# A change to a kernel

A Trainium2 kernel in raw Bass. Each change is traced through the code before it is run; then its result is given, and at the end why.

## The inputs

From the reference program:

~~~python
kernel_name = 'mk_perceiver_d1_seqx_r2_09b28c'
~~~

The reference program's inputs, by name, type and shape:

~~~text
x: float32 [8, 128, 512]
ctx_1024: float32 [8, 2048, 512]
L0_xattn_Wq: float32 [512, 512]
L0_xattn_Wk: float32 [512, 512]
L0_xattn_Wv: float32 [512, 512]
L0_xattn_Wo: float32 [512, 512]
L0_xattn_bo: float32 [512]
L0_attn_wq: float32 [512, 1024]
L0_attn_wk_down: float32 [512, 64]
L0_attn_wv_down: float32 [512, 64]
L0_attn_wk_up: float32 [32, 128]
L0_attn_wv_up: float32 [32, 128]
L0_attn_wo: float32 [1024, 512]
L0_ffn_Wg: float32 [512, 8]
L0_ffn_Wu: float32 [8, 512, 1024]
L0_ffn_Wd: float32 [8, 1024, 512]
L0_ffn_W1: float32 [512, 1024]
L0_ffn_W2: float32 [1024, 512]
~~~

## The kernel

This version passes the check below. Parts that the changes do not touch are left out, as marked.

~~~python
from contextlib import ExitStack
import concourse.bass as bass
from concourse import mybir
F32 = mybir.dt.float32
F32R = mybir.dt.float32r
U32 = mybir.dt.uint32
ALU = mybir.AluOpType
ACT = mybir.ActivationFunctionType
AX_X = mybir.AxisListType.X
P = 128
EPS = 1e-5
B, T, D = 8, 128, 512
# ... lines 13 to 16 left out
E, F = 8, 1024
MAX_TILES = B * T // P + (2 * B * T - E) // P + E
DC = D // P
# ... lines 20 to 25 left out
AHEAD = 1
CH = 8
def weight_chunk(up, down, i):
    if i < DC:
        return up[:, i, :]
    return down[:, 2 * (i - DC):2 * (i - DC) + 2, :].rearrange("p f n -> p (f n)")
def weight_source(up_ap, down_ap, i):
    if i < DC:
        return up_ap[i * P:(i + 1) * P, :]
    return down_ap[2 * (i - DC) * P:2 * (i - DC + 1) * P, :].rearrange("(f p) n -> p f n", p=P)
def raw_chunk(raw_u, raw_d, i):
    if i < DC:
        return raw_u[:, i, :]
    return raw_d[:, 2 * (i - DC):2 * (i - DC) + 2, :]
def cross_attention(nc, x_ap, ctx_ap, wq_ap, wk_ap, wv_ap, q_dram, o_dram, rows_dram):
    with ExitStack() as ctx:
        def sb(name, shape, dt):
            return ctx.enter_context(nc.sbuf_tensor(name, shape, dt))
        def sem(name):
            return ctx.enter_context(nc.semaphore(name))
        wk = sb("wk", [P, 2, DC, D], F32R)
        wv = sb("wv", [P, 2, DC, D], F32R)
# ... lines 48 to 51 left out
        vt = sb("vt", [P, MT, D], F32)
        qa = sb("qa", [P, XH, T], F32R)
        qb = sb("qb", [P, XH, T], F32R)
# ... lines 55 to 58 left out
        one = sb("one", [P, 1], F32)
        zero = sb("zero", [P, D], F32)
# ... lines 61 to 70 left out
        x_all = probs[:, :, :].rearrange("p a (b d) -> p (a b) d", d=D)
# ... lines 72 to 94 left out
        raw_in = [sem("raw_in0"), sem("raw_in1")]
        hi_done = sem("hi_done")
# ... lines 97 to 117 left out
        HT = HB * T
# ... lines 119 to 124 left out
        def _(sp):
            sp.dma_start(x_all[:, 0:HB], x_ap[0:HB].rearrange("b t d -> t b d")).then_inc(x_in[0], 16)
            sp.dma_start(wq, wq_ap.rearrange("(c p) n -> p c n", p=P)).then_inc(wq_in, 16)
            for n in range(NW):
                w_ap, c = (wk_ap, wv_ap)[n // 2], 2 * (n % 2)
                if n >= 2:
                    sp.wait_ge(split_done, n - 1)
                sp.dma_start(stage[:, n % 2], w_ap[c * P:(c + 2) * P, :].rearrange("(c p) n -> p c n", p=P)) \
                    .then_inc(raw_in[n % 2], 16)
            sp.wait_ge(zero_ok, 1)
            for n in range(B * T // P, MAX_TILES + 2):
                sp.dma_start(rows_dram[n], zero[:, :]).then_inc(zeroed, 16)
            with sp.Fori(0, B) as b:
                for k in range(LB):
                    sp.wait_ge(split_done, b * LB + (NW + k - 1))
                    sp.dma_start(stage[:, k % 2],
                                 ctx_ap[bass.ds(b, 1), k // 2, :, 2 * (k % 2):2 * (k % 2) + 2, :]
                                 .rearrange("o p c m -> (o p) c m")).then_inc(raw_in[k % 2], 16)
            sp.wait_ge(zeroed, 16 * (MAX_TILES + 2 - B * T // P))
        @block.gpsimd
        def _(pool):
            for count in (s_done, exp_done, pT_even, pT_odd, r_copied, on_done, o_stored):
                pool.sem_inc(count, AHEAD)
            pool.memset(zero[:, :], 0.0).then_inc(zero_ok, 1)
            pool.memset(one[:, :], 1.0).then_inc(ident_ok, 1)
# ... lines 150 to 152 left out
            pool.affine_select(out=ident[:, :], in_=ident[:, :], compare_op=ALU.not_equal, fill=1.0, base=0,
                               pattern=[[-1, P]], channel_multiplier=1).then_inc(ident_ok, 1)
            pool.wait_ge(ident_ok, 4)
            def split(hi, lo, slot, loads, before):
                pool.wait_ge(raw_in[slot], loads)
                nc.gpsimd.tensor_tensor(hi, stage[:, slot], one[:, 0:1].unsqueeze(2).broadcast_to([P, 2, QT]),
                                        ALU.mult).then_inc(hi_done, 1)
                pool.wait_ge(hi_done, before + 1)
                nc.gpsimd.tensor_tensor(lo, stage[:, slot], hi, ALU.subtract).then_inc(split_done, 1)
# ... lines 162 to 169 left out
            with pool.Fori(0, B) as b:
# ... lines 171 to 177 left out
        def _(pe):
# ... lines 179 to 203 left out
            with pe.Fori(0, B) as b:
                def scores(h):
                    for j in range(4):
                        if h == 0:
                            pe.wait_ge(k_lo, b * (NQ * PAIRS) + ((NQ - 1) * PAIRS + j + 1))
                        else:
                            pe.wait_ge(exp_done, AHEAD + b * (2 * XH) + (2 * (h - 1) + j // 2 + 1))
# ... lines 211 to 215 left out
                pe.wait_ge(exp_done, AHEAD + b * (2 * XH))
# ... lines 217 to 235 left out
                def transposes(h):
                    e = h % 2
                    for j in range(4):
                        if j % 2 == 0:
                            pe.wait_ge(exp_done, AHEAD + b * (2 * XH) + (2 * h + j // 2 + 1))
# ... lines 241 to 243 left out
                        elif n == 2:
                            pe.wait_ge(r_copied, b + AHEAD)
                        else:
                            h3, j3 = (n - 3) // 4, (n - 3) % 4
                            pe.wait_ge((pT_even, pT_odd)[h3 % 2], AHEAD + b * MT + (4 * (h3 // 2) + j3 + 1))
# ... lines 249 to 252 left out
                def values(p, part):
                    if p == 0 and part == 0:
                        pe.wait_ge(on_done, AHEAD + b)
                        pe.wait_ge(v_copied, (b + 1) * MT)
                    pe.wait_ge(pT_even, AHEAD + b * MT + (4 * p + 2 * (part + 1)))
                    pe.wait_ge(pT_odd, AHEAD + b * MT + (4 * p + 2 * (part + 1)))
# ... lines 259 to 284 left out
        def _(act):
            act.dma_start(x_all[:, HB:B], x_ap[HB:B].rearrange("b t d -> t b d")).then_inc(x_in[1], 16)
            act.sem_inc(proj_done, 2 * GQ)
# ... lines 288 to 299 left out
            with act.Fori(0, B) as b:
                act.wait_ge(s_done, AHEAD + b * (2 * XH))
                for w, dst in enumerate((qa, qb)):
                    d = dst[:, :, :].bitcast(F32).rearrange("p (h e) t -> p h e t", e=2)
                    for e in range(2):
                        for to in range(2):
                            act.dma_start(d[to * XD:(to + 1) * XD, :, e, :],
                                          q_dram[w, :, e * XD:(e + 1) * XD, bass.ds(b * T, T)]
# ... lines 308 to 336 left out
                act.wait_ge(on_done, AHEAD + b + 1)
                act.dma_start(o_dram[bass.ds(b, 1)].rearrange("o p h t -> (o p) h t"), on[:, :, :]) \
                    .then_inc(o_stored, 16)
            act.wait_ge(o_stored, AHEAD + 16 * B)
        @block.vector
        def _(dve):
            for half in range(2):
# ... lines 344 to 352 left out
                nc.vector.tensor_scalar(rstd[:, half * HB:(half + 1) * HB], mv[:, half * HB:(half + 1) * HB, 1], EPS,
                                        None, ALU.add).then_inc(bn_done, 1)
            for n in range(B):
                if n % HB == 0:
                    dve.wait_ge(rstd_done, n // HB + 1)
                nc.vector.tensor_scalar(x_all[:, n, :], x_all[:, n, :], mv[:, n, 0:1], rstd[:, n:n + 1],
                                        ALU.subtract, ALU.mult).then_inc(xn_done, 1)
# ... lines 360 to 364 left out
            for half in range(2):
                for i in range(HB):
# ... lines 367 to 370 left out
                    nc.vector.tensor_copy(xnT[:, :, i * T:(i + 1) * T], ps_t[:, n % 2, :, :]).then_inc(xT_copied, 1)
                for p in range(PAIRS):
                    q_low(half * PAIRS + p)
            with dve.Fori(0, B) as b:
# ... lines 375 to 382 left out
                def maxes(h):
                    for j in range(2):
                        dve.wait_ge(s_done, AHEAD + b * (2 * XH) + (2 * h + j + 1))
# ... lines 386 to 388 left out
                    nc.vector.tensor_scalar(nmax[:, h:h + 1], smax[:, h, 0:1], smax[:, h, 1:2], -X_SCALE,
                                            ALU.max, ALU.mult).then_inc(nmax_done, 1)
# ... lines 391 to 398 left out
                dve.wait_ge(exp_done, AHEAD + (b + 1) * (2 * XH))
                nc.vector.tensor_tensor(rtot[:, :], rsum[:, :, 0], rsum[:, :, 1], ALU.add).then_inc(sum_done, 1)
# ... lines 401 to 405 left out
                dve.wait_ge(o_stored, AHEAD + b * 16)
                dve.wait_ge(r_done, b + 1)
                nc.vector.tensor_copy(on[:, :, :], ps_r).then_inc(r_copied, 1)
                dve.wait_ge(r_copied, b + (AHEAD + 1))
                nc.vector.tensor_tensor(on[:, :, :], ps_o[:, :, :], on[:, :, :], ALU.mult).then_inc(on_done, 1)
def self_attention(nc, x_ap, bo_ap, wxo_ap, wq_ap, wkd_ap, wvd_ap, wku_ap, wvu_ap, wo_ap, wg_ap, up_ap, down_ap,
                   o_dram, rows_dram, x2, xn3, logits, raw_u, raw_d, hu, hd, raw_in, hi_done, one):
    with ExitStack() as ctx:
        def sb(name, shape, dt=F32):
            return ctx.enter_context(nc.sbuf_tensor(name, shape, dt))
        def sem(name):
            return ctx.enter_context(nc.semaphore(name))
        HB = B // 2
        RL = REP * LAT
        wxo = sb("wxo", [P, PAIRS, D])
        wq = sb("wq2", [P, DC, SH * SD])
        wo = sb("wo2", [P, SH, D])
# ... lines 423 to 427 left out
        wqlT = sb("wqlT", [P, SKV, D])
        wql = sb("wql", [P, DC, SKV, RL])
        wol = sb("wol", [P, SKV, D])
        wg = sb("wg", [P, DC, E])
        bo = sb("bo", [P, D])
# ... lines 433 to 437 left out
        hold = sb("hold", [P, 1])
        o_in = sb("o_in", [P, B, PAIRS, P])
        xnT = sb("xnT", [P, B, DC, T])
        qlT = sb("qlT", [P, SKV, B * T])
        vl = sb("vl", [P, B, SKV * LAT])
        sm = sb("sm", [P, 2, SKV, REP, T])
        pT = sb("pT2", [P, SKV, REP, T])
        uT = sb("uT", [P, SKV, T])
# ... lines 446 to 453 left out
        wqT = qlT[:, :, :].rearrange("p g (a n) -> p (g a) n", n=D)
# ... lines 455 to 513 left out
        def copy(ins, name):
            ins.then_inc(copied[PLACE[name][0]], 1)
# ... lines 516 to 522 left out
        consts = sem("consts")
# ... lines 524 to 540 left out
        def _(sp):
            sp.dma_start(wxo[:, :, :], wxo_ap.rearrange("(c p) n -> p c n", p=P)).then_inc(wxo_in, 16)
            sp.dma_start(bo[:, :], bo_ap.rearrange("(a n) -> a n", a=1).broadcast_to([P, D])).then_inc(bo_in, 16)
            for i, ap in enumerate((wku_ap, wvu_ap)):
                sp.dma_start(wup[:, i, :], ap).then_inc(wup_in, 16)
            sp.dma_start(wq[:, :, :], wq_ap.rearrange("(c p) n -> p c n", p=P)).then_inc(wq_in, 16)
            for w, ap in ((wkd, wkd_ap), (wvd, wvd_ap)):
                sp.dma_start(w[:, :, :], ap.rearrange("(c p) n -> p c n", p=P)).then_inc(wkv_in, 16)
            sp.dma_start(wo[:, :, :], wo_ap.rearrange("(c p) n -> p c n", p=P)).then_inc(wo_in, 16)
            sp.dma_start(wg[:, :, :], wg_ap.rearrange("(c p) n -> p c n", p=P)).then_inc(wg_in, 16)
            for i in range(CH):
                sp.dma_start(raw_chunk(raw_u, raw_d, i), weight_source(up_ap[0], down_ap[0], i)) \
                    .then_inc(raw_in[i], 16)
            sp.wait_ge(xn_done, 2 * B)
            sp.dma_start(rows_dram[0:B].rearrange("s t d -> t s d"), xn3[:, :, :]).then_inc(xn3_stored, 16)
            sp.wait_ge(xn3_stored, 16)
            for i in range(CH):
                sp.wait_ge(raw_in[i], 16)
        @block.gpsimd
        def _(pool):
            pool.memset(mhalf[:, :], -0.5).then_inc(consts, 1)
            pool.memset(ident[:, :], 0.0).then_inc(consts, 1)
            pool.memset(mask[:, :], 0.0).then_inc(consts, 1)
            pool.memset(one[:, :], 1.0).then_inc(one_set, 1)
            pool.wait_ge(consts, 3)
            pool.affine_select(out=ident[:, :], in_=ident[:, :], compare_op=ALU.not_equal, fill=1.0, base=0,
                               pattern=[[-1, P]], channel_multiplier=1).then_inc(consts, 1)
            pool.affine_select(out=mask[:, :], in_=mask[:, :], compare_op=ALU.is_ge, fill=-(2.0 ** 100), base=0,
                               pattern=[[-1, P]], channel_multiplier=1).then_inc(consts, 1)
            pool.wait_ge(bo_in, 16)
            pool.wait_ge(x_got, 16)
            for s in range(B):
                nc.gpsimd.tensor_tensor(x2[:, s, :], x2[:, s, :], bo[:, :], ALU.add).then_inc(xb_done, 1)
# ... lines 574 to 578 left out
            for s in range(B):
# ... lines 580 to 583 left out
                pool.wait_ge(raw_in[s], 16)
                nc.gpsimd.tensor_tensor(weight_chunk(hu, hd, s), weight_chunk(raw_u, raw_d, s),
                                        one[:, 0:1].broadcast_to([P, F]), ALU.mult).then_inc(hi_done, 1)
        @block.tensor
        def _(pe):
# ... lines 589 to 601 left out
            def turn_norm(name, s, wait):
                await_empty(pe, name)
                pe.wait_ge(xn_done, wait)
                transpose_all(name, [xn3[:, s, c * P:(c + 1) * P] for c in range(DC)])
# ... lines 606 to 656 left out
            def scores(s):
                half = s // HB
                for g in range(SKV):
# ... lines 660 to 665 left out
                    fill(nc.tensor.matmul(bank(name), qlT[:, g, s * T:(s + 1) * T], kl[:, s % HB, g, :],
                                          start=False, stop=True), name)
            def attend(s):
# ... lines 669 to 674 left out
                for g in range(SKV):
                    await_copied(pe, f"pT{s}{g}")
                    for r in range(REP):
                        mm = nc.tensor.matmul(bank(f"u{s}")[r * LAT:(r + 1) * LAT, g * T:(g + 1) * T],
# ... lines 679 to 685 left out
            def gate(s):
                await_empty(pe, f"lg{s}")
                await_copied(pe, f"x3T{s}")
                fill(accumulate(bank(f"lg{s}")[:, 0:E], [(x3T[:, s % 2, c, :], wg[:, c, :]) for c in range(DC)]),
# ... lines 690 to 693 left out
            pe.wait_ge(consts, 5)
# ... lines 695 to 747 left out
        def _(act):
# ... lines 749 to 758 left out
            def spread_keys(half, g):
                name = f"kl{half}{g}"
                await_filled(act, name)
                for r in range(REP):
                    rows = slice(r * LAT, (r + 1) * LAT)
                    ins = nc.scalar.activation(kl[rows, :, g, r * T:(r + 1) * T],
                                               bank(name)[rows, :].rearrange("p (s t) -> p s t", s=HB), ACT.Copy)
                copy(ins, name)
            def exps(s):
                par = s % 2
                for g in range(SKV):
                    act.wait_ge(nmx_done, s * SKV + (g + 1))
                    for r in range(REP):
                        ins = nc.scalar.activation(sm[:, par, g, r, :], bank(f"sc{s}{g}")[:, r * T:(r + 1) * T],
                                                   ACT.Exp, bias=nmx[:, par, g, r:r + 1], scale=S_SCALE,
                                                   accum_out=sums[:, par, g, r:r + 1])
                    copy(ins, f"sc{s}{g}")
            for n, (a, b) in enumerate(((0, 1), (1, 2), (2, B))):
                act.dma_start(o_in[:, a:b], o_dram[a:b].rearrange("s p h t -> p s h t")).then_inc(o_got[n], 16)
                if n == 0:
                    act.dma_start(x2[:, :, :], x_ap.rearrange("s t d -> t s d")).then_inc(x_got, 16)
            act.wait_ge(consts, 5)
# ... lines 781 to 805 left out
            for g in range(SKV):
                take(f"ql0{g}", qlT[:, g, 0:HB * T])
            exps(0)
            exps(1)
            for s in range(B):
# ... lines 811 to 813 left out
                if s == 2:
                    for g in range(SKV):
                        take(f"ql1{g}", qlT[:, g, HB * T:B * T])
# ... lines 817 to 826 left out
        def _(dve):
            steps = [0]
            def link(ins):
                steps[0] += 1
                ins.then_inc(dve_step, 1)
                dve.wait_ge(dve_step, steps[0])
# ... lines 833 to 842 left out
            def add(name, s):
                par = s % 2
                await_filled(dve, name)
                copy(nc.vector.tensor_tensor(x2[:, s, :], bank(name), x2[:, s, :], ALU.add), name)
                await_copied(dve, name)
                nc.vector.memset(hold[:, :], 0.0)
                link(nc.vector.bn_stats(stats[:, par, :], x2[:, s, :]))
                nc.vector.memset(hold[:, :], 0.0)
                link(nc.vector.bn_aggr(mv[:, par, :], stats[:, par, :]))
                nc.vector.tensor_scalar(rstd[:, par, :], mv[:, par, 1:2], EPS, None, ALU.add).then_inc(var_done, 1)
            def norm(s, n):
                par = s % 2
                dve.wait_ge(rstd_done, n + 1)
                nc.vector.tensor_scalar(xn3[:, s, :], x2[:, s, :], mv[:, par, 0:1], rstd[:, par, :], ALU.subtract,
                                        ALU.mult).then_inc(xn_done, 1)
            def maxes(s):
                par = s % 2
                for g in range(SKV):
                    await_filled(dve, f"sc{s}{g}")
                    link(nc.vector.tensor_reduce(mx[:, par, g, :], bank(f"sc{s}{g}")
                                                 .rearrange("p (r t) -> p r t", r=REP), AX_X, ALU.max))
                    nc.vector.tensor_scalar(nmx[:, par, g, :], mx[:, par, g, :], -S_SCALE, None, ALU.mult) \
                        .then_inc(nmx_done, 1)
            def normalise(s):
                par = s % 2
                for g in range(SKV):
                    await_copied(dve, f"sc{s}{g}")
                    link(nc.vector.reciprocal(inv[:, par, g, :], sums[:, par, g, :]))
                    t = sm[:, par, g]
                    nc.vector.tensor_tensor(t, t, inv[:, par, g, :].unsqueeze(2).broadcast_to([P, REP, T]),
                                            ALU.mult).then_inc(p_done, 1)
            for s in range(B):
                dve.wait_ge(xb_done, s + 1)
                add(f"out{s}", s)
                if s:
                    norm(s - 1, s - 1)
            norm(B - 1, B - 1)
            maxes(0)
            maxes(1)
            normalise(0)
            for s in range(B):
                take(f"pT{s}1", pT[:, 1])
                take(f"u{s}", uT[:, :, :])
                if s + 1 < B:
                    normalise(s + 1)
                add(f"wo{s}", s)
                if s == 2:
                    norm(s, B + s)
                if s + 2 < B:
                    maxes(s + 2)
                if s != 2:
                    norm(s, B + s)
                if s >= HB:
                    await_filled(dve, f"lg{s - HB}")
                    copy(nc.vector.tensor_copy(logits[:, s - HB, :], bank(f"lg{s - HB}")[:, 0:E]), f"lg{s - HB}")
# ... lines 898 to 904 stand in the diff
        def sem(name):
            return ctx.enter_context(nc.semaphore(name))
        FC = F // P
        NT = B * T // P
        NH = F // 512
        hu = [hu0, sb("hu1", [P, DC, F], F32R)]
        hd = [hd0, sb("hd1", [P, FC, D], F32R)]
        lu = [sb(f"lu{i}", [P, DC, F], F32R) for i in range(2)]
        ld = [sb(f"ld{i}", [P, FC, D], F32R) for i in range(2)]
        ident = sb("ident3", [P, P])
        before = sb("before", [P, P])
        ones = sb("ones3", [P, P])
        row = sb("row", [P, D])
        rowT_h = sb("rowT_h", [P, DC, P], F32R)
        rowT_l = sb("rowT_l", [P, DC, P], F32R)
        g = sb("g", [P, NH, 512])
# ... lines 921 to 928 stand in the diff
        lmax = sb("lmax", [P, NT])
        den = sb("den", [P, NT])
        rden = sb("rden3", [P, NT])
        top = sb("top", [P, NT, 8])
        index = sb("index", [P, NT, 8], U32)
        index_f = sb("index_f", [P, NT, 2])
        weight = sb("weight", [P, NT, 2])
        hit = sb("hit", [P, 2, NT, E])
        both = sb("both", [P, NT, E])
        rank = sb("rank", [P, NT, E])
        earlier = sb("earlier", [P, NT + 1, E])
        full = sb("full", [P, E, NT - 1])
        n_tiles = sb("n_tiles", [P, E])
        first = sb("first", [P, E + 1])
        first_i = sb("first_i", [P, E + 1], U32)
        slot = sb("slot", [P, 2, NT])
        slot_i = sb("slot_i", [P, 2, NT], U32)
        up_ps = ctx.enter_context(nc.psum_tensor("up_ps", [P, NH, 512], F32))
        gT_ps = ctx.enter_context(nc.psum_tensor("gT_ps", [P, NH, 4, P], F32))
        down_ps = ctx.enter_context(nc.psum_tensor("down_ps", [P, D], F32))
        rowT_ps = ctx.enter_context(nc.psum_tensor("rowT_ps", [P, DC, P], F32))
        rank_ps = ctx.enter_context(nc.psum_tensor("rank_ps", [P, NT, E], F32, ))
        total_ps = ctx.enter_context(nc.psum_tensor("total_ps", [P, 512], F32))
        consts = sem("consts3")
        route = sem("route")
        e_done = sem("e_done")
        hits_done = sem("hits_done")
        counted = sem("counted")
        slots_done = sem("slots_done")
        firsts_done = sem("firsts_done")
        rows_sent = sem("rows_sent")
        row_in = sem("row_in")
        rowT_done = sem("rowT_done")
        rowTh_done = sem("rowTh_done")
        rowTl_done = sem("rowTl_done")
        up_done = sem("up_done")
        gelu_done = sem("gelu_done")
        gT_done = sem("gT_done")
        gTh_done = sem("gTh_done")
        gTl_done = sem("gTl_done")
# ... lines 969 to 977 stand in the diff
            lo = eng.value_load(first_i[0:1, bass.ds(e, 1)], min_val=NT, max_val=MAX_TILES)
            hi = eng.value_load(first_i[0:1, bass.ds(e + 1, 1)], min_val=NT + 1, max_val=MAX_TILES)
            return lo, hi
        @block.sync
        def _(sp):
            def load_raw(s):
                for i in range(CH):
# ... lines 985 to 1017 stand in the diff
                    pool.indirect_dma_start(
# ... lines 1019 to 1038 stand in the diff
                pe.wait_ge(row_in, n * 16 + 16)
                pe.wait_ge(rowTh_done, n + AHEAD)
                pe.wait_ge(rowTl_done, n + AHEAD)
                for c in range(DC):
                    mm = nc.tensor.transpose(rowT_ps[:, c, :], row[:, c * P:(c + 1) * P], ident[:, :])
                mm.then_inc(rowT_done, 1)
            def turn_hidden(t, n):
                pe.wait_ge(gelu_done, t * 2 + (n + 1))
                pe.wait_ge(gTl_done, t * 2 + (n + 2 * AHEAD - 1))
                for i in range(4):
                    mm = nc.tensor.transpose(gT_ps[:, n, i, :], g[:, n, i * P:(i + 1) * P], ident[:, :])
                mm.then_inc(gT_done, 1)
            def tile(t, par, chunks):
                wu, wd, ru, rd = hu[par], hd[par], lu[par], ld[par]
                pe.wait_ge(hi_done, chunks + DC)
                for n in range(NH):
                    cols = slice(n * 512, (n + 1) * 512)
                    if n == 0:
                        pe.wait_ge(rowTh_done, t + (AHEAD + 1))
                    for c in range(DC):
                        nc.tensor.matmul(up_ps[:, n, :], rowT_h[:, c, :], wu[:, c, cols], start=(c == 0), stop=False)
                    if n == 0:
                        pe.wait_ge(rowTl_done, t + (AHEAD + 1))
                    for c in range(DC):
                        nc.tensor.matmul(up_ps[:, n, :], rowT_l[:, c, :], wu[:, c, cols], start=False, stop=False)
                for n in range(NH):
                    cols = slice(n * 512, (n + 1) * 512)
                    for c in range(DC):
                        if n == 0:
                            pe.wait_ge(lo_done, chunks + (c + 1))
                        mm = nc.tensor.matmul(up_ps[:, n, :], rowT_h[:, c, :], ru[:, c, cols], start=False,
                                              stop=(c == DC - 1))
                    mm.then_inc(up_done, 1)
                turn_hidden(t, 0)
                turn(t + 1)
                turn_hidden(t, 1)
                pe.wait_ge(hi_done, chunks + CH)
                pe.wait_ge(y_copied, t + AHEAD)
                for f in range(FC):
                    if f % 4 == 0:
                        pe.wait_ge(gTh_done, t * 2 + (f // 4 + 1))
                    nc.tensor.matmul(down_ps[:, :], gT_h[:, f, :], wd[:, f, :], start=(f == 0), stop=False)
                for f in range(FC):
                    if f % 4 == 0:
                        pe.wait_ge(gTl_done, t * 2 + (f // 4 + 2 * AHEAD + 1))
                    nc.tensor.matmul(down_ps[:, :], gT_l[:, f, :], wd[:, f, :], start=False, stop=False)
                for f in range(FC):
                    if f % 2 == 0:
# ... lines 1087 to 1093 stand in the diff
            pe.wait_ge(hits_done, 1)
            nc.tensor.matmul(rank_ps[:, :, :], before[:, :], both[:, :, :], start=True, stop=True)
            nc.tensor.matmul(total_ps[:, 0:NT * E], ones[:, :], both[:, :, :], start=True, stop=True) \
                .then_inc(counted, 1)
            with pe.Fori(2, NT) as t:
                tile(t, 0, 0)
            pe.wait_ge(firsts_done, 1)
            with pe.Fori(0, E // 2) as j:
                for k in range(2):
                    with pe.Fori(*bounds(pe, j * 2 + k)) as t:
                        tile(t, 1 - k, j * (2 * CH) + CH * (k + 1))
        @block.scalar
        def _(act):
            def load_row(n):
                act.dma_start(row[:, :], rows_dram[bass.ds(n, 1)].rearrange("o p d -> (o p) d")).then_inc(row_in, 16)
# ... lines 1109 to 1117 stand in the diff
                    if i == DC and first is not None:
                        act.wait_ge(down_done, first)
                    nc.scalar.activation(weight_chunk(hu[s % 2], hd[s % 2], i), weight_chunk(raw_u, raw_d, i), ACT.Copy) \
                        .then_inc(hi_done, 1)
            def tile(t, before_load=None):
                for n in range(NH):
                    act.wait_ge(up_done, t * 2 + (n + 1))
                    nc.scalar.activation(g[:, n, :], up_ps[:, n, :], ACT.Gelu).then_inc(gelu_done, 1)
                for n in range(NH):
                    act.wait_ge(gT_done, t * 2 + (n + 1))
                    nc.scalar.activation(gT_h[:, 4 * n:4 * n + 4, :], gT_ps[:, n], ACT.Copy).then_inc(gTh_done, 1)
                round_row(t + 1)
                if before_load:
                    before_load()
                load_row(t + 2)
            act.sem_inc(rowTh_done, AHEAD)
            act.dma_start(row[:, :], rows_dram[0]).then_inc(row_in, 16)
            round_row(0)
            load_row(1)
            act.wait_ge(route, 2)
            nc.scalar.activation(probs[:, :, :], probs[:, :, :], ACT.Exp).then_inc(e_done, 1)
            for t in range(2):
                tile(t)
            round_weights(1, None)
            with act.Fori(2, NT - 2) as t:
                tile(t)
            tile(NT - 2, lambda: act.wait_ge(rows_sent, 16 * 2 * NT))
            tile(NT - 1)
            act.wait_ge(firsts_done, 1)
            for e in range(E):
# ... lines 1148 to 1156 stand in the diff
            def link(ins):
                steps[0] += 1
                ins.then_inc(route, 1)
                dve.wait_ge(route, steps[0])
            def row_rest(n):
                dve.wait_ge(rowTh_done, n + (AHEAD + 1))
                nc.vector.tensor_tensor(rowT_l[:, :, :], rowT_ps[:, :, :], rowT_h[:, :, :], ALU.subtract) \
                    .then_inc(rowTl_done, 1)
            def hidden_rest(t):
                for n in range(NH):
                    dve.wait_ge(gTh_done, t * 2 + (n + 1))
                    nc.vector.tensor_tensor(gT_l[:, 4 * n:4 * n + 4, :], gT_ps[:, n], gT_h[:, 4 * n:4 * n + 4, :],
                                            ALU.subtract).then_inc(gTl_done, 1)
            def add_shared(t):
                dve.wait_ge(down_done, t + 1)
                x2t = x2[:, bass.ds(t, 1), :].rearrange("p o d -> p (o d)")
                nc.vector.tensor_tensor(x2t, down_ps[:, :], x2t, ALU.add).then_inc(y_copied, 1)
            def spread(ap):
                return ap.unsqueeze(2).broadcast_to([P, NT, E])
            dve.sem_inc(rowTl_done, AHEAD)
            dve.sem_inc(gTl_done, 2 * AHEAD)
            dve.sem_inc(y_copied, AHEAD)
# ... lines 1179 to 1185 stand in the diff
                                        weight_chunk(hu[0], hd[0], i), ALU.subtract).then_inc(lo_done, 1)
            hidden_rest(0)
            row_rest(1)
            add_shared(0)
            dve.wait_ge(e_done, 1)
            link(nc.vector.tensor_reduce(den[:, :], probs[:, :, :], AX_X, ALU.add))
            link(nc.vector.reciprocal(rden[:, :], den[:, :]))
            link(nc.vector.tensor_tensor(probs[:, :, :], probs[:, :, :], spread(rden[:, :]), ALU.mult))
            for t in range(NT):
                last = nc.vector.max(top[:, t, :], probs[:, t, :])
            link(last)
            for t in range(NT):
# ... lines 1198 to 1204 stand in the diff
            nc.vector.tensor_tensor(both[:, :, :], hit[:, 0], hit[:, 1], ALU.add).then_inc(hits_done, 1)
            link(nc.vector.tensor_tensor(den[:, :], top[:, :, 0], top[:, :, 1], ALU.add))
# ... lines 1207 to 1212 stand in the diff
            row_rest(2)
            add_shared(1)
            dve.wait_ge(counted, 1)
            for t in range(NT):
                link(nc.vector.tensor_tensor(earlier[:, t + 1, :], total_ps[:, t * E:(t + 1) * E], earlier[:, t, :],
                                             ALU.add))
            link(nc.vector.tensor_tensor(full[:, :, :], earlier[:, NT, :].unsqueeze(2).broadcast_to([P, E, NT - 1]),
                                         thr[:, :].unsqueeze(1).broadcast_to([P, E, NT - 1]), ALU.is_gt))
            link(nc.vector.tensor_reduce(n_tiles[:, :], full[:, :, :], AX_X, ALU.add))
            for e in range(E):
                link(nc.vector.tensor_scalar(first[:, e + 1:e + 2], n_tiles[:, e:e + 1], first[:, e:e + 1], 1.0,
                                             ALU.add, ALU.add))
            nc.vector.tensor_copy(first_i[:, :], first[:, :]).then_inc(firsts_done, 1)
            link(nc.vector.tensor_tensor(rank[:, :, :], rank_ps[:, :, :], earlier[:, 0:NT, :], ALU.add))
            link(nc.vector.scalar_tensor_tensor(out=rank[:, :, :], in0=first[:, 0:E].unsqueeze(1)
                                                .broadcast_to([P, NT, E]), scalar=float(P), in1=rank[:, :, :],
                                                op0=ALU.mult, op1=ALU.add))
            for k in range(2):
                link(nc.vector.tensor_tensor(hit[:, k], hit[:, k], rank[:, :, :], ALU.mult))
                link(nc.vector.tensor_reduce(slot[:, k, :], hit[:, k], AX_X, ALU.add))
            nc.vector.tensor_copy(slot_i[:, :, :], slot[:, :, :]).then_inc(slots_done, 1)
            with dve.Fori(2, NT) as t:
                hidden_rest(t)
                row_rest(t + 1)
                add_shared(t)
            dve.wait_ge(firsts_done, 1)
            with dve.Fori(0, E) as e:
                with dve.Fori(*bounds(dve, e)) as t:
# ... lines 1241 to 1258 stand in the diff
        x2 = ctx.enter_context(nc.sbuf_tensor("x2", [P, B, D], F32))
        xn3 = ctx.enter_context(nc.sbuf_tensor("xn3", [P, B, D], F32))
        logits = ctx.enter_context(nc.sbuf_tensor("logits", [P, B, E], F32))
        raw_u = ctx.enter_context(nc.sbuf_tensor("raw_u", [P, DC, F], F32))
        raw_d = ctx.enter_context(nc.sbuf_tensor("raw_d", [P, F // P, D], F32))
        hu = ctx.enter_context(nc.sbuf_tensor("hu0", [P, DC, F], F32R))
        hd = ctx.enter_context(nc.sbuf_tensor("hd0", [P, F // P, D], F32R))
        one = ctx.enter_context(nc.sbuf_tensor("one2", [P, 1], F32))
        raw_in = [ctx.enter_context(nc.semaphore(f"raw_in_w{i}")) for i in range(CH)]
# ... lines 1268 to 1274 stand in the diff
    from concourse import mybir as _mybir
    from concourse.bass_utils import run_bass_kernel_spmd as _run
    a = {k: _np.asarray(v) for k, v in inputs.items()}
    ctx_t = a["ctx_1024"].reshape(B, NQ, QT, DC, P).transpose(0, 1, 4, 3, 2)
    laid = [
        ("x", a["x"]), ("ctx", ctx_t), ("xq", a["L0_xattn_Wq"]), ("xk", a["L0_xattn_Wk"]),
        ("xv", a["L0_xattn_Wv"]), ("xo", a["L0_xattn_Wo"]), ("xbo", a["L0_xattn_bo"]),
        ("sq", a["L0_attn_wq"]), ("skd", a["L0_attn_wk_down"]), ("svd", a["L0_attn_wv_down"]),
        ("sku", a["L0_attn_wk_up"]), ("svu", a["L0_attn_wv_up"]), ("so", a["L0_attn_wo"]),
        ("gate", a["L0_ffn_Wg"]),
        ("up", _np.concatenate([a["L0_ffn_W1"][None], a["L0_ffn_Wu"]])),
        ("down", _np.concatenate([a["L0_ffn_W2"][None], a["L0_ffn_Wd"]])),
    ]
    nc = _bacc.Bacc("TRN2", target_bir_lowering=False, num_devices=1, dynamic_dma_scratch_size=4096)
    arrays, args = {}, []
    for name, v in laid:
        v = _np.ascontiguousarray(v)
        arrays[f"in_{name}_dram"] = v
        args.append(nc.dram_tensor(f"in_{name}_dram", v.shape, _mybir.dt.from_np(v.dtype), kind="ExternalInput").ap())
    args.append(nc.dram_tensor("out_0_dram", (B, T, D), _mybir.dt.float32, kind="ExternalOutput").ap())
    perceiver_block(nc, *args)
    r = _run(nc, [arrays], core_ids=[0])
    return r.results[0]["out_0_dram"]
~~~

## The check

Each version is built for the chip and then run in the instruction-level simulator with its race detector on. The run must end, and the outputs must be finite and agree with the reference within bounds. A version can fail by a data race, a semaphore race, a deadlock, NaN or inf, wrong values, a read of memory that it has not written, or a refusal by the build. The simulator fills memory that was never written with NaN and refuses most reads of bytes that still belong to an earlier tile. The race detector takes semaphore waits and drains, with what follows from them, as order. Queue order serves between TensorE's matmuls and transposes, except in the row-tile case below; on another engine it does not order a compute instruction's write after an earlier compute instruction's read, whatever the distance. It also counts as data races, when nothing orders them, two engines on one PSUM bank and 32-partition quadrant, reads included; two matmuls from different row tiles of one tiling mode into one bank and quadrant; and two Pool instructions in which different Q7 cores both read or both write the same 16 partitions, the cores being counted from each operand's start partition. A wait on an engine's compute instruction covers its earlier compute instructions. Most reads of SBUF or PSUM bytes last written under another tensor's name are refused, padding included.

## Change 1, to the kernel above

~~~diff
--- before.py
+++ after.py
@@ -898,7 +898,7 @@
             for s in range(4, B):
                 await_filled(dve, f"lg{s}")
                 copy(nc.vector.tensor_copy(logits[:, s, :], bank(f"lg{s}")[:, 0:E]), f"lg{s}")
-def experts(nc, up_ap, down_ap, out_ap, rows_dram, x2, xn3, logits, raw_u, raw_d, hu0, hd0, raw_in, hi_done, one):
+def experts(nc, up_ap, down_ap, out_ap, rows_dram, meta_dram, x2, xn3, logits, raw_u, raw_d, hu0, hd0, raw_in, hi_done, one):
     with ExitStack() as ctx:
         def sb(name, shape, dt=F32):
             return ctx.enter_context(nc.sbuf_tensor(name, shape, dt))
@@ -921,8 +921,12 @@
         gT_h = sb("gT_h", [P, FC, P], F32R)
         gT_l = sb("gT_l", [P, FC, P], F32R)
         y = sb("y", [P, D])
-        picked = [xn3, raw_u[:, :, :].rearrange("p c (h d) -> p (c h) d", d=D)]
-        hold = sb("hold3", [P, 1])
+        token = sb("token", [P, NT])
+        tags = sb("tags", [P, 2, NT, 2])
+        pad = sb("pad", [P, MAX_TILES, 2])
+        hold = sb("hold3", [P, MAX_TILES + 1])
+        target = sb("target", [P, 1], U32)
+        tag = sb("tag", [P, MAX_TILES + 1, 2])
         iota = sb("iota", [P, E])
         thr = sb("thr", [P, NT - 1])
         probs = sb("probs3", [P, NT, E])
@@ -969,9 +973,10 @@
         down_done = sem("down_done")
         lo_done = sem("lo_done")
         y_copied = sem("y_copied")
-        y_stored = sem("y_stored")
-        got = [sem(f"got{t}") for t in range(NT)]
-        mixed = sem("mixed")
+        tags_set = sem("tags_set")
+        padded = sem("padded")
+        tags_in = sem("tags_in")
+        added = sem("added")
         out_stored = sem("out_stored")
         block = ctx.enter_context(nc.Block())
         def bounds(eng, e):
@@ -985,33 +990,53 @@
                     sp.wait_ge(lo_done, CH * (s - 1) + i + 1)
                     sp.dma_start(raw_chunk(raw_u, raw_d, i), weight_source(up_ap[s], down_ap[s], i)) \
                         .then_inc(raw_in[i], 16)
-            for s in range(1, E + 1):
+            def store_out(t):
+                sp.wait_ge(y_copied, t + (AHEAD + 1))
+                sp.dma_start(out_ap[t], x2[:, t, :]).then_inc(out_stored, 16)
+            sp.wait_ge(tags_set, 1)
+            sp.dma_start(meta_dram.rearrange("(p r) w -> p r w", p=P), pad[:, :, :]).then_inc(padded, 16)
+            load_raw(1)
+            for t in range(NT - 2):
+                store_out(t)
+            load_raw(2)
+            for t in range(NT - 2, NT):
+                store_out(t)
+            sp.wait_ge(added, 16 * 2 * NT)
+            sp.dma_start(tag[:, 0:MAX_TILES, :], meta_dram.rearrange("(r p) w -> p r w", p=P)).then_inc(tags_in, 16)
+            for s in range(3, E + 1):
                 load_raw(s)
-            for t in range(NT):
-                sp.wait_ge(mixed, 2 * (t + 1))
-                sp.dma_start(out_ap[t], x2[:, t, :]).then_inc(out_stored, 16)
             sp.wait_ge(out_stored, 16 * NT)
         @block.gpsimd
         def _(pool):
-            pool.sem_inc(y_stored, 16 * (NT - 1))
             pool.memset(ident[:, :], 0.0).then_inc(consts, 1)
             pool.memset(before[:, :], 0.0).then_inc(consts, 1)
             pool.memset(ones[:, :], 1.0).then_inc(consts, 1)
             pool.memset(hold[:, :], 0.0).then_inc(consts, 1)
+            pool.iota(token[:, :], pattern=[[P, NT]], base=0, channel_multiplier=1,
+                      allow_small_or_imprecise_dtypes=True).then_inc(consts, 1)
             pool.iota(iota[:, :], pattern=[[1, E]], base=0, channel_multiplier=0,
                       allow_small_or_imprecise_dtypes=True).then_inc(consts, 1)
             pool.iota(thr[:, :], pattern=[[P, NT - 1]], base=P, channel_multiplier=0,
                       allow_small_or_imprecise_dtypes=True).then_inc(consts, 1)
-            pool.wait_ge(consts, 6)
+            pool.wait_ge(consts, 7)
             pool.affine_select(out=ident[:, :], in_=ident[:, :], compare_op=ALU.not_equal, fill=1.0, base=0,
                                pattern=[[-1, P]], channel_multiplier=1).then_inc(consts, 1)
             pool.affine_select(out=before[:, :], in_=before[:, :], compare_op=ALU.is_ge, fill=1.0, base=0,
                                pattern=[[-1, P]], channel_multiplier=1).then_inc(consts, 1)
-            def weights_rest(s):
-                for i in range(CH):
+            def weights_rest(s, chunks):
+                for i in chunks:
                     pool.wait_ge(hi_done, s * CH + (i + 1))
                     nc.gpsimd.tensor_tensor(weight_chunk(lu[s % 2], ld[s % 2], i), weight_chunk(raw_u, raw_d, i),
                                             weight_chunk(hu[s % 2], hd[s % 2], i), ALU.subtract).then_inc(lo_done, 1)
+            def add_rows(t):
+                pool.wait_ge(y_copied, t + (AHEAD + 1))
+                nc.gpsimd.tensor_tensor(hold[:, bass.ds(t, 1)], hold[:, 0:1], hold[:, 0:1], ALU.add)
+                pool.indirect_dma_start(
+                    out=out_ap.rearrange("b t d -> (b t) d"),
+                    out_offset=bass.IndirectOffsetOnAxis(
+                        ap=target[:, :], axis=0),
+                    in_=y[:, :], in_offset=None, bounds_check=B * T - 1, oob_is_err=False,
+                    compute_op=ALU.add).then_inc(added, 16)
             pool.wait_ge(slots_done, 1)
             for t in range(NT):
                 for k in range(2):
@@ -1019,20 +1044,31 @@
                         out=rows_dram.rearrange("n p d -> (n p) d"),
                         out_offset=bass.IndirectOffsetOnAxis(ap=slot_i[:, k, t:t + 1], axis=0),
                         in_=xn3[:, t, :], in_offset=None).then_inc(rows_sent, 16)
-            for s in range(1, E + 1):
-                weights_rest(s)
-            pool.wait_ge(lo_done, CH * (E + 1))
-            pool.wait_ge(rows_sent, 16 * 2 * NT)
-            end = pool.value_load(first_i[0:1, E:E + 1], min_val=NT, max_val=MAX_TILES)
-            pool.wait_ge(row_in, end * 16 + 32)
-            pool.wait_ge(y_stored, end * 16)
-            nc.gpsimd.tensor_tensor(hold[:, :], hold[:, :], hold[:, :], ALU.add)
+            weights_rest(1, range(CH))
+            pool.wait_ge(tags_set, 2)
+            pool.wait_ge(padded, 16)
             for t in range(NT):
                 for k in range(2):
                     pool.indirect_dma_start(
-                        out=picked[k][:, t, :], out_offset=None,
-                        in_=rows_dram.rearrange("n p d -> (n p) d"),
-                        in_offset=bass.IndirectOffsetOnAxis(ap=slot_i[:, k, t:t + 1], axis=0)).then_inc(got[t], 16)
+                        out=meta_dram, out_offset=bass.IndirectOffsetOnAxis(ap=slot_i[:, k, t:t + 1], axis=0),
+                        in_=tags[:, k, t, :], in_offset=None).then_inc(added, 16)
+            pool.wait_ge(firsts_done, 1)
+            pool.wait_ge(tags_in, 16)
+            pool.wait_ge(out_stored, 16 * NT)
+            for e in range(E):
+                lo, hi = bounds(pool, e)
+                if e + 2 <= E:
+                    weights_rest(e + 2, range(DC))
+                add_rows(lo)
+                if e + 2 <= E:
+                    weights_rest(e + 2, range(DC, CH))
+                with pool.Fori(lo + 1, hi) as t:
+                    add_rows(t)
+            end = pool.value_load(first_i[0:1, E:E + 1], min_val=NT, max_val=MAX_TILES)
+            pool.wait_ge(row_in, end * 16 + 32)
+            pool.wait_ge(rows_sent, 16 * 2 * NT)
+            pool.wait_ge(added, end * 16 + NT * 16)
+            nc.gpsimd.tensor_tensor(hold[:, 1:2], hold[:, 0:1], hold[:, 0:1], ALU.add)
         @block.tensor
         def _(pe):
             def turn(n):
@@ -1087,7 +1123,7 @@
                         pe.wait_ge(lo_done, chunks + (DC + f // 2 + 1))
                     mm = nc.tensor.matmul(down_ps[:, :], gT_h[:, f, :], rd[:, f, :], start=False, stop=(f == FC - 1))
                 mm.then_inc(down_done, 1)
-            pe.wait_ge(consts, 8)
+            pe.wait_ge(consts, 9)
             turn(0)
             tile(0, 0, 0)
             tile(1, 0, 0)
@@ -1109,9 +1145,6 @@
             def round_row(n):
                 act.wait_ge(rowT_done, n + 1)
                 nc.scalar.activation(rowT_h[:, :, :], rowT_ps[:, :, :], ACT.Copy).then_inc(rowTh_done, 1)
-            def store(t):
-                act.wait_ge(y_copied, t + (AHEAD + 1))
-                act.dma_start(rows_dram[bass.ds(t, 1)].rearrange("o p d -> (o p) d"), y[:, :]).then_inc(y_stored, 16)
             def round_weights(s, first):
                 for i in range(CH):
                     act.wait_ge(raw_in[i], 16 * (s + 1))
@@ -1148,9 +1181,7 @@
                 if e + 2 <= E:
                     round_weights(e + 2, act.value_load(first_i[0:1, e:e + 1], min_val=NT, max_val=MAX_TILES))
                 with act.Fori(*bounds(act, e)) as t:
-                    store(t - 1)
                     tile(t)
-            store(act.value_load(first_i[0:1, E:E + 1], min_val=NT, max_val=MAX_TILES) - 1)
         @block.vector
         def _(dve):
             steps = [0]
@@ -1179,7 +1210,8 @@
             row_rest(0)
             link(nc.vector.tensor_reduce(lmax[:, :], logits[:, :, :], AX_X, ALU.max))
             link(nc.vector.tensor_tensor(probs[:, :, :], logits[:, :, :], spread(lmax[:, :]), ALU.subtract))
-            nc.vector.memset(y[:, :], 0.0)
+            nc.vector.memset(pad[:, :, 1:2], 0.0)
+            nc.vector.memset(pad[:, :, 0:1].bitcast(U32), B * T).then_inc(tags_set, 1)
             for i in range(CH):
                 dve.wait_ge(hi_done, i + 1)
                 nc.vector.tensor_tensor(weight_chunk(lu[0], ld[0], i), weight_chunk(raw_u, raw_d, i),
@@ -1198,7 +1230,7 @@
                 last = nc.vector.max_index(index[:, t, :], top[:, t, :], probs[:, t, :])
             link(last)
             link(nc.vector.tensor_copy(index_f[:, :, :], index[:, :, 0:2]))
-            dve.wait_ge(consts, 8)
+            dve.wait_ge(consts, 9)
             for k in range(2):
                 link(nc.vector.tensor_tensor(hit[:, k], iota[:, :].unsqueeze(1).broadcast_to([P, NT, E]),
                                              index_f[:, :, k:k + 1].broadcast_to([P, NT, E]), ALU.is_equal))
@@ -1207,6 +1239,10 @@
             link(nc.vector.reciprocal(rden[:, :], den[:, :]))
             link(nc.vector.tensor_tensor(weight[:, :, :], top[:, :, 0:2], rden[:, :].unsqueeze(2)
                                          .broadcast_to([P, NT, 2]), ALU.mult))
+            for k in range(2):
+                link(nc.vector.tensor_copy(tags[:, k, :, 0].bitcast(U32), token[:, :]))
+                ins = nc.vector.tensor_copy(tags[:, k, :, 1], weight[:, :, k])
+            ins.then_inc(tags_set, 1)
             link(nc.vector.memset(earlier[:, 0, :], 0.0))
             link(nc.vector.memset(first[:, 0:1], float(NT)))
             hidden_rest(1)
@@ -1241,18 +1277,15 @@
                     hidden_rest(t)
                     row_rest(t + 1)
                     dve.wait_ge(down_done, t + 1)
-                    dve.wait_ge(y_stored, t * 16)
-                    nc.vector.tensor_copy(y[:, :], down_ps[:, :]).then_inc(y_copied, 1)
-            for t in range(NT):
-                dve.wait_ge(got[t], 32)
-                for k in range(2):
-                    nc.vector.scalar_tensor_tensor(out=x2[:, t, :], in0=picked[k][:, t, :], scalar=weight[:, t, k:k + 1],
-                                                   in1=x2[:, t, :], op0=ALU.mult, op1=ALU.add).then_inc(mixed, 1)
-                    if k == 0:
-                        dve.wait_ge(mixed, 2 * t + 1)
+                    dve.wait_ge(added, t * 16 + NT * 16)
+                    dve.wait_ge(tags_in, 16)
+                    nc.vector.tensor_copy(target[:, :], tag[:, bass.ds(t, 1), 0:1].rearrange("p o w -> p (o w)").bitcast(U32))
+                    nc.vector.tensor_scalar(y[:, :], down_ps[:, :], tag[:, bass.ds(t, 1), 1:2].rearrange("p o w -> p (o w)"),
+                                            None, ALU.mult).then_inc(y_copied, 1)
 def perceiver_block(nc, x, ctx_t, xq, xk, xv, xo, xbo, sq, skd, svd, sku, svu, so, gate, up, down, out):
     q_dram = nc.dram_tensor("q_scratch", (2, PAIRS, P, B * T), F32, kind="Internal").ap()
     o_dram = nc.dram_tensor("o_scratch", (B, P, PAIRS, T), F32, kind="Internal").ap()
+    meta_dram = nc.dram_tensor("meta_scratch", (MAX_TILES * P, 2), F32, kind="Internal").ap()
     rows_dram = nc.dram_tensor("rows_scratch", (MAX_TILES + 2, P, D), F32, kind="Internal").ap()
     cross_attention(nc, x, ctx_t, xq, xk, xv, q_dram, o_dram, rows_dram)
     with ExitStack() as ctx:
@@ -1268,7 +1301,7 @@
         hi_done = ctx.enter_context(nc.semaphore("hi_done_w"))
         self_attention(nc, x, xbo, xo, sq, skd, svd, sku, svu, so, gate, up, down, o_dram, rows_dram,
                        x2, xn3, logits, raw_u, raw_d, hu, hd, raw_in, hi_done, one)
-        experts(nc, up, down, out, rows_dram, x2, xn3, logits, raw_u, raw_d, hu, hd, raw_in, hi_done, one)
+        experts(nc, up, down, out, rows_dram, meta_dram, x2, xn3, logits, raw_u, raw_d, hu, hd, raw_in, hi_done, one)
 def kernel(**inputs):
     import numpy as _np
     import concourse.bacc as _bacc
~~~

### Trace

1. The diff, in order.
- `experts` gains `meta_dram`.
- SBUF: `picked` (views only) goes; `token`, `tags`, `pad`, `target` and `tag` come; `hold` grows to [P, 32].
- Semaphores: `y_stored`, eight `got` and `mixed` go; `tags_set`, `padded`, `tags_in` and `added` come.
- SP: stores `pad` to `meta_dram`, stores x2 to `out_ap` earlier, reloads `meta_dram` into `tag`, and splits `load_raw`.
- Pool: one more iota, waits of 7, split `weights_rest`, metadata scatters, and `add_rows` accumulating into `out_ap`.
- PE: consts wait of 9. ACT: `store` removed.
- DVE: pad memsets, tags copies, scaled y and target; the final mixing goes.
- Caller: `meta_scratch` of (MAX_TILES*P, 2), passed through.

2. Constants. NT = 8, E = 8, and MAX_TILES = 8 + 2040//128 + 8 = 31. `meta_dram` has 3968 rows of two floats.

3. Does SBUF still fit? The headroom is small, so the bytes are added.
- Outer: x2, xn3, raw_u, raw_d, hu0 and hd0 take 98304; logits 256; one2 up to 32.
- Experts weights: 98304. Three P by P constants: 1536. row, rowT_h and rowT_l: 6144. g, gT_h and gT_l: 12288. y: 2048.
- The old small tensors take about 2880 with 32-byte rounding.
- New ones: token 32, tags 128, pad 256, hold 128, target 32, tag 256, together 832.
- The total is about 222620. Active space is 229376, less the 4096 scratch named in the `Bacc` call: 225280. About 2600 bytes remain. Semaphores go down by six.

4. Consts. Pool increments for ident, before, ones, hold, token, iota and thr: seven, matching `wait_ge(consts, 7)`. Two selects make 9, matching PE and DVE. DVE reads `token` after its wait of 9, so the iota is covered.

5. The pad. DVE writes `pad[:, :, 1:2]`, then `pad[:, :, 0:1].bitcast(U32)` with B*T = 1024 and `.then_inc(tags_set, 1)`. The increment covers the earlier memset, and both columns are filled. SP waits for `tags_set` 1 and stores [P, 31, 2], which matches 3968 rows.

6. The tags. For each k, column 0 is a U32 copy of `token` and column 1 is `weight[:, :, k]`, whose producer was linked. The final column-1 copy raises `tags_set` to 2, and the first column-1 copy is earlier on DVE and so covered. The token is 128*i + partition, the flat row of `(b t)`. Both increments of `tags_set` come from DVE in order, so SP's wait for 1 can only be met by the first.

7. Metadata scatter. Pool waits `slots_done`, `tags_set` 2 and `padded` 16, then issues 16 scatters. Slots begin at 8*128 = 1024 and end below 31*128, as `first` starts at NT and each expert takes its tile count. Slots are unique, so no row is named twice, and every scatter follows the pad store. `added` reaches 256, SP waits exactly 16*2*8 = 256, then loads `tag`. Could an accumulate contribute to that 256? Pool waits `tags_in` before any `add_rows`, so it cannot. Slot r*128+p lands in `tag[p, r]`, the row layout of `rows_dram`.

8. DVE routed loop. At t=8 the wait is 8*16+128 = 256: all scatters. At t=9 it is 272: tile 8's accumulate has landed. At t=30 it is 608, that is 256 + 22*16, so tiles 8 to 29 are in. `target` and `y` are therefore never overwritten while the previous DMA reads them. Is `target` ready for Pool? The `y_copied` increment sits on the later `tensor_scalar`, and Pool waits t+2: initial 1, plus t+1 increments. Covered. `tag` is read after `tags_in`; columns 8 to 30 were all loaded. `tensor_scalar` has one PSUM tensor and an F32 [P,1] scalar in SBUF, which is legal; U32 values up to 1024 are exact in fp32.

9. Accumulation into `out_ap`. The Trainium skill's DMA page warns that an accumulating DMA can lose another access to the same bytes, and that duplicate indices in one DMA lose additions. Base stores: Pool waits `out_stored` 128, all eight. Accumulate t+1 is issued only after DVE's y for t+1, which waited for accumulate t. Within a tile the rows belong to one expert, and top-2 gives distinct experts, so real tokens are unique. Padding rows carry 1024, above `bounds_check` 1023, with `oob_is_err=False`, so they are skipped. The accumulate is issued from GpSimd, as that page requires. Padding data is finite: `rows_dram` 8 to 32 was zeroed, and the weight is 0.

10. Base stores. `store_out(t)` waits `y_copied` t+2, the increment of `add_shared(t)`. Nothing writes x2 later. The old y memset had served the removed `store`; y is now written whole before its first DMA.

11. Can SP and Pool block each other? SP: pad store, `load_raw(1)` (needs DVE's lo_done), stores 0 to 5 (y_copied to 7), `load_raw(2)` (needs Pool's `weights_rest(1)`), stores 6 and 7, then `added` 256. Pool scatters metadata after `weights_rest(1)`, needing none of SP's later work. Then it waits `tags_in` and `out_stored`, and SP reaches both. `load_raw(3)` needs lo_done 17 and up, from Pool at e=0.

12. Expert step e with L = first[e]. Pool's up part needs hi_done (e+2)*8+4. ACT rounds these after tile L-1, from raws that SP loads once `weights_rest(e+1)` is done. Pool then waits in `add_rows(L)` for y_copied L+2. PE's tile L uses weights e+1, whose low parts are complete. ACT's tile L follows its down rounding, which needs down_done L (tile L-1) and raws freed earlier. Pool had issued the accumulate of L-1, so DVE can pass. Then the down part runs. For e=7 `e + 2 <= E` is false, and only adds remain. No cycle is present.

13. Weight buffers. Low up chunks of s=e+2 are written after ACT's hi_done, and ACT had waited up_done of tile L-1; down chunks follow the down_done wait. The last PE reads are covered.

14. Does `pool.Fori(lo + 1, hi)` cope with an expert of one tile, where lo+1 = hi? The printed code shows only loops with at least one trip in these dynamic bounds, and the Trainium skill does not say. If the loop tested late, Pool would wait on a tile out of turn. Nothing printed shows such behaviour, so a risk stays open here.

15. `hold`. Each `add_rows` writes column t, 8 to 30, reads column 0, set by the memset under the consts wait. `ds(lo,1)` with a maximum of 31 fits 32 columns. The operands start at partition 0, so each Q7 core keeps its own partitions. The closing write to column 1 overlaps nothing.

16. End. `added` totals 256 + 16*(end-8) = 16*end + 128, exactly the last wait. `row_in` totals 16*(end+2), also matching. ACT's removed stores leave no wait on `y_stored`.

17. Weighing. No fault was found on the printed lines. The riskiest new access is the read-modify-write of `out_ap`, closed by `pool.wait_ge(out_stored, 16 * NT)` and `dve.wait_ge(added, t * 16 + NT * 16)`. The remaining doubts are the possible zero-trip loop and the builder's acceptance of the accumulating scatter. The forecast is a pass.

Verdict before the run: it passes the check (chance of passing: 79 in 100).

### Result

The version passed the check. It also gave the right result on a Trainium2 chip.

## Why change 1 passed

A near version failed with a data race:

~~~text
RaceCondition: Single-core race (core 0)
READ(hold3) without proper synchronization with prior op WRITE(hold3) which is Pool instruction #241, but this READ is only synchronized with Pool instructions through #220.
Prior Instruction I-3579 :  PL TensorTensor wait:S[y_copied]>=R[Pool_tmp_3576] out=[dt.float32@hold3_set:[[1, 128], [1, 1]]] in=[dt.float32@hold3_set:[[1, 128], [1, 1]], dt.float32@hold3_set:[[1, 128], [1, 1]]] op=AluOpType.add 
Current Instruction I-3601 :  PL TensorTensor wait:S[y_copied]>=R[Pool_tmp_3598] out=[dt.float32@hold3_set:[[1, 128], [1, 1]]] in=[dt.float32@hold3_set:[[1, 128], [1, 1]], dt.float32@hold3_set:[[1, 128], [1, 1]]] op=AluOpType.add 
~~~

From that version to this one:

~~~diff
--- before.py
+++ after.py
@@ -925,5 +925,5 @@
         tags = sb("tags", [P, 2, NT, 2])
         pad = sb("pad", [P, MAX_TILES, 2])
-        hold = sb("hold3", [P, 1])
+        hold = sb("hold3", [P, MAX_TILES + 1])
         target = sb("target", [P, 1], U32)
         tag = sb("tag", [P, MAX_TILES + 1, 2])
@@ -1031,5 +1031,5 @@
             def add_rows(t):
                 pool.wait_ge(y_copied, t + (AHEAD + 1))
-                nc.gpsimd.tensor_tensor(hold[:, :], hold[:, :], hold[:, :], ALU.add)
+                nc.gpsimd.tensor_tensor(hold[:, bass.ds(t, 1)], hold[:, 0:1], hold[:, 0:1], ALU.add)
                 pool.indirect_dma_start(
                     out=out_ap.rearrange("b t d -> (b t) d"),
@@ -1069,5 +1069,5 @@
             pool.wait_ge(rows_sent, 16 * 2 * NT)
             pool.wait_ge(added, end * 16 + NT * 16)
-            nc.gpsimd.tensor_tensor(hold[:, :], hold[:, :], hold[:, :], ALU.add)
+            nc.gpsimd.tensor_tensor(hold[:, 1:2], hold[:, 0:1], hold[:, 0:1], ALU.add)
         @block.tensor
         def _(pe):
~~~

The easiest place to break was the small Pool add before each accumulating DMA. The near version ran `nc.gpsimd.tensor_tensor(hold[:, :], hold[:, :], hold[:, :], ALU.add)` on a one-column `hold3`, so each add read what the previous add wrote. Its only wait was `y_copied`. The message names I-3579 and I-3601, both such adds (likely from successive `add_rows` calls). It says that the read follows a Pool write at #241 with synchronization only through #220. The deciding rule comes from the message: Pool queue order does not order that write before the read.

This version writes `hold[:, bass.ds(t, 1)]` and reads `hold[:, 0:1]`. Column 0 is written only by the memset, which `pool.wait_ge(consts, 7)` covers. Writes go to columns 8 to 30, one per tile, and the closing add writes column 1, so no add reads or rewrites another add's output. `[P, MAX_TILES + 1]` gives 32 columns, which also holds an index at the declared maximum of 31.

The real data is ordered separately. `pool.wait_ge(out_stored, 16 * NT)` puts the base stores first, and `dve.wait_ge(added, t * 16 + NT * 16)` keeps one accumulate at a time and protects `y` and `target`.

The trace in hindsight. The forecast was right. Step 15 met the deciding place: it recorded that the adds write columns 8 to 30, read column 0 and close on column 1. It did not say that reading back the previous add's column would be a race, and step 17 ranked the `out_ap` accumulate as the main risk instead. Steps 8, 9 and 16 close that one soundly. Step 14 rested on an unknown about zero-trip loops. The result settles it only if some expert had exactly one tile, which is not shown. The builder's acceptance of the accumulating scatter, left open in step 17, is settled.

To carry over. When a Pool compute instruction is added inside a loop only to carry a wait, check whether it reads or rewrites bytes that its own previous trip wrote, and whether a semaphore wait covers that write.
